# A change to a kernel

A Trainium2 kernel in raw Bass. Each change is traced through the code before it is run; then its result is given, and at the end why.

## The inputs

The reference program's inputs, by name, type and shape:

~~~text
x: float32 [128, 64, 768]
adj: bool [128, 64, 64]
L0_gnn_Wq: float32 [768, 768]
L0_gnn_bq: float32 [768]
L0_gnn_Wk: float32 [768, 768]
L0_gnn_bk: float32 [768]
L0_gnn_Wv: float32 [768, 768]
L0_gnn_bv: float32 [768]
L0_gnn_Wf: float32 [768, 768]
L0_gnn_bf: float32 [768]
L1_gnn_W: float32 [12, 768, 64]
L1_gnn_b: float32 [64]
L1_gnn_w_src: float32 [12, 64, 1]
L1_gnn_w_dst: float32 [12, 64, 1]
L1_gnn_H_w: float32 [768, 768]
L1_gnn_H_b: float32 [768]
~~~

## The kernel

This version passes the check below. Parts that the changes do not touch are left out, as marked.

~~~python
from contextlib import ExitStack
import concourse.bass as bass
import numpy as np
from concourse import mybir
F32 = mybir.dt.float32
F16 = mybir.dt.float16
BF16 = mybir.dt.bfloat16
U32 = mybir.dt.uint32
U8 = mybir.dt.uint8
ALU = mybir.AluOpType
ACT = mybir.ActivationFunctionType
AX_X = mybir.AxisListType.X
AX_XY = mybir.AxisListType.XY
MAX_OVER_PARTITIONS = bass.bass_isa.ReduceOp.max
P = 128
T = 2
# ... lines 17 to 20 left out
DMA = 16
HN = 1024.0
W_TOP = 2.0 ** 13
HV = 2.0 ** -19
# ... lines 25 to 27 left out
WQ, WK, WV, WF, WL, WG = range(6)
BY_LARGEST = (WV, WL)
def after(eng, sem, count):
    if not isinstance(count, int) or count > 0:
        eng.wait_ge(sem, count)
# ... lines 33 to 38 left out
def build_two_layer_gnn(nc, x, adj, wq, bq, wk, bk, wv, bv, wf, bf, wl, b1, w_src, w_dst, wg, bg, out):
    G, N, C = x.shape
    KT = C // P
    H0, H1 = C // 128, w_src.shape[0]
    E1 = C // H1
    PARTS1 = 3 * H1
    GROUPS = G * N // (P * T)
# ... lines 46 to 50 left out
    with ExitStack() as ctx:
        def sb(name, shape, dt=F32):
            return ctx.enter_context(nc.sbuf_tensor(name, shape, dt))
        def sem(name):
            return ctx.enter_context(nc.semaphore(name))
        pair_att = [ctx.enter_context(nc.psum_tensor(f"pair_att{t}", [P, 1024], F32)) for t in range(2)]
        pair_prj = [ctx.enter_context(nc.psum_tensor(f"pair_prj{t}", [P, 1024], F32)) for t in range(2)]
# ... lines 58 to 61 left out
        bg_row = sb("bg_row", [P, C])
        src_row = sb("src_row", [P, C])
        dst_row = sb("dst_row", [P, C])
# ... lines 65 to 67 left out
        ident = sb("ident", [P, P])
# ... lines 69 to 80 left out
        minus_half = sb("minus_half", [P, T])
# ... lines 82 to 86 left out
        w_undo = sb("w_undo", [P, 8])
# ... lines 88 to 91 left out
        bn_out = [sb(f"bn_out{n}", [P, T, 2, 6]) for n in range(2)]
# ... lines 93 to 96 left out
        keep_rstd = sb("keep_rstd", [P, T])
        keep_shift = sb("keep_shift", [P, T])
# ... lines 99 to 101 left out
        src_dst = sb("src_dst", [P, T, 2, H1])
# ... lines 103 to 106 left out
        def units(first, n):
            return arena[:, first * C:(first + n) * C]
# ... lines 109 to 113 left out
        h1v_hi, h1v_lo = split(0, "p (t c) -> p t c", t=T)
        gate = tiles(2)
        s1, s2, s3 = units(4, 1), units(5, 1), units(6, 1)
        pt1_hi, pt1_lo = split(7, "p (a n) -> p a n", a=H1)
        ht1_hi, ht1_lo = split(9, "p (k n) -> p k n", k=KT)
        keep = tiles(11)
        rows = tiles(13)
        x1 = tiles(15)
# ... lines 122 to 125 left out
        pt0 = units(21, 2).rearrange("p (t h n) -> p t h n", t=T, h=H0)
        p0_place = sb("p0_place", [P, (T * H0 + 2) * N])
        p0 = p0_place[:, N:N + C].rearrange("p (h n) -> p h n", h=T * H0)
        p1_place = sb("p1_place", [P, (T * (H1 + 1) + 1) * N])
# ... lines 130 to 139 stand in the diff
        const_loaded = sem("const_loaded")
        columns_loaded = sem("columns_loaded")
# ... lines 142 to 152 left out
        rows_loaded = sem("rows_loaded")
# ... lines 154 to 158 left out
        bn_done = [sem(f"bn_done{n}") for n in range(2)]
# ... lines 160 to 193 left out
        x1_ready = sem("x1_ready")
        kept = sem("kept")
        h_psum = sem("h_psum")
        h_hi_ready = sem("h_hi_ready")
        th_ready = sem("th_ready")
        h_ready = sem("h_ready")
        src_prod = sem("src_prod")
        dst_prod = sem("dst_prod")
        src_ready = sem("src_ready")
        dst_ready = sem("dst_ready")
# ... lines 204 to 212 left out
        g_psum = sem("g_psum")
        g_ready = sem("g_ready")
        gate_ready = sem("gate_ready")
# ... lines 216 to 221 left out
        exp1_ready = sem("exp1_ready")
# ... lines 223 to 226 left out
        pt1_psum = sem("pt1_psum")
        pt1_hi_ready = sem("pt1_hi_ready")
        pt1_ready = sem("pt1_ready")
        o_psum = sem("o_psum")
        o_norm = sem("o_norm")
        o_biased = sem("o_biased")
        o_min = sem("o_min")
        h_again = sem("h_again")
        o_exp = sem("o_exp")
# ... lines 236 to 238 left out
        summed = sem("summed")
        y_ready = sem("y_ready")
        block = ctx.enter_context(nc.Block())
        def columns(half):
            return slice(half * (C // 2), (half + 1) * (C // 2))
        def diagonal(pair, g):
            v = pair.rearrange("p (w n) -> p w n", n=P)
            return v[N * g:N * g + N, 1 - g:7 - g, N * g:N * g + N]
# ... lines 247 to 256 left out
        def _(sp):
# ... lines 258 to 279 left out
            def one(i, now, mid, last, nxt):
# ... lines 281 to 295 left out
                if now and mid:
                    after_alone(sp, eye_made, rows1_ready, 2 * j + 2)
                    after_alone(sp, eye_made, kept, j + 1)
                    sp.dma_start(x1, x_g[i]).then_inc(x1_loaded, DMA)
            steps(sp, one)
            sp.wait_ge(out_stored, 2 * DMA * GROUPS)
        @block.tensor
        def _(pe):
            def weight(m, k, part):
                return (w_hi, w_lo)[part][:, m, k, :]
            def project_rows(m, lhs, t, pair, done):
                for lo, hi in ((0, 512), (512, C)):
                    for k in range(KT):
                        for n, (a, b) in enumerate(((0, 0), (0, 1), (1, 0))):
                            mm = nc.tensor.matmul(pair[:, lo:hi], lhs(a, k), weight(m, k, b)[:, lo:hi],
                                                  start=(k == 0 and n == 0), stop=(k == KT - 1 and n == 2))
                mm.then_inc(done, 1)
            def project_columns(m, half, pair, done):
                for c in range(3):
                    o = (3 * half + c) * P
                    for k in range(KT):
                        for n, (a, b) in enumerate(((0, 0), (0, 1), (1, 0))):
                            mm = nc.tensor.matmul(pair[:, c * 256:(c + 1) * 256], weight(m, k, a)[:, o:o + P],
                                                  (ht0_hi, ht0_lo)[b][:, k, :],
                                                  start=(k == 0 and n == 0), stop=(k == KT - 1 and n == 2))
                mm.then_inc(done, 1)
            def transpose_rows(t, done):
# ... lines 323 to 335 stand in the diff
                    parts = ((pt1_hi, h1v_hi), (pt1_hi, h1v_lo), (pt1_lo, h1v_hi))
                    for n, (pt, hv) in enumerate(parts):
                        mm = nc.tensor.matmul(pair_att[t][:, c], pt[:, a, :], hv[:, t, c], start=(n == 0), stop=(n == 2))
                mm.then_inc(o_psum, 1)
# ... lines 340 to 342 left out
                transpose_rows(t, t0_psum)
            def one(i, now, mid, last, nxt):
# ... lines 345 to 351 stand in the diff
                        pe.wait_ge(v_ready, 2 * i + t + 1)
                    project_rows(WL, lambda a, k: (ht1_hi, ht1_lo)[a][:, k, t * P:(t + 1) * P], t,
                                 pair_prj[t], h_psum)
                if now:
                    if first:
                        pe.wait_ge(weight_ready, 2 * WQ + 1)
# ... lines 358 to 360 left out
                if last:
                    pe.wait_ge(exp1_ready, 2 * p + 1)
# ... lines 363 to 365 left out
                if now:
                    if first:
                        pe.wait_ge(weight_ready, 2 * WQ + 2)
# ... lines 369 to 374 left out
                if last:
                    pe.wait_ge(h_ready, 2 * p + 2)
                    pe.wait_ge(pt1_ready, 4 * p + 2)
                    attend1(0)
                if now:
                    if first:
# ... lines 381 to 387 stand in the diff
                    transpose_p1(1, 1)
                if now:
                    if first:
# ... lines 391 to 404 left out
                if now:
                    pe.wait_ge(k_ready, 2 * i + 2)
                    for t in range(T):
# ... lines 408 to 413 left out
                        for h in range(H0):
                            mm = nc.tensor.matmul(pair_att[t][:, h * P:(h + 1) * P], qt[:, h, t * P:(t + 1) * P],
# ... lines 416 to 436 left out
                for t in range(T):
# ... lines 438 to 444 left out
                    if now:
                        pe.wait_ge(v_ready, 2 * i + t + 1)
                        pe.wait_ge(pt0_ready, 2 * i + t + 1)
                        for h in range(H0):
                            mm = nc.tensor.matmul(pair_att[t][:, h * P:(h + 1) * P], vals[:, t, h * P:(h + 1) * P],
# ... lines 450 to 464 left out
                if mid:
# ... lines 466 to 477 left out
                    for t in range(T):
                        pe.wait_ge(logit_lhs_ready, 2 * j + t + 1)
                        pe.wait_ge(logit_rhs_ready, 2 * j + t + 1)
                        for lo, hi in ((0, 512), (512, C)):
                            mm = nc.tensor.matmul(pair_att[t][:, lo:hi], logit_lhs[0:3 * PARTS1, t, :],
# ... lines 483 to 496 left out
        def _(dve):
            made = [0]
            def scale(ins):
# ... lines 500 to 502 left out
            def col(tensor, n):
                return tensor[:, n:n + 1]
# ... lines 505 to 507 left out
            def largest(m, half):
                dve.wait_ge(weight_loaded[m][half], DMA)
                nc.vector.tensor_reduce(w_top[:, m, half:half + 1], staging[m][:, :, columns(half)], AX_XY, ALU.max,
                                        apply_absolute_value=True).then_inc(weight_top[m], 1)
            def scale_weight(m):
                dve.wait_ge(weight_all, m + 1)
                scale(nc.vector.tensor_tensor(col(w_pow, m), w_all[:, m, 0:1], w_all[:, m, 1:2],
                                              ALU.max if m in BY_LARGEST else ALU.add))
                power_of_two(col(w_pow, m), col(w_pow, m))
                scale(nc.vector.reciprocal(col(w_rec, m), col(w_pow, m)))
                nc.vector.tensor_scalar(col(w_scale, m), col(w_rec, m), W_TOP, None, ALU.mult).then_inc(weight_scaled, 1)
                undo = 1.0 / W_TOP if m == WF else 1.0 / (W_TOP * HN)
                scale(nc.vector.tensor_scalar(col(w_undo, m), col(w_pow, m), undo, None, ALU.mult))
                if m == WV:
                    dve.wait_ge(const_loaded, 6 * DMA)
                    scale(nc.vector.tensor_reduce(col(w_pow, 6), bv_row[:], AX_X, ALU.max, apply_absolute_value=True))
                    power_of_two(col(w_pow, 6), col(w_pow, 6))
                    scale(nc.vector.tensor_scalar(col(v_bound, 0), col(w_pow, 6), 2.0, None, ALU.mult))
                    scale(nc.vector.scalar_tensor_tensor(col(v_bound, 0), col(w_pow, WV), 2048.0, col(v_bound, 0),
                                                         ALU.mult, ALU.add))
                    power_of_two(col(v_bound, 1), col(v_bound, 0))
                    scale(nc.vector.reciprocal(col(v_bound, 2), col(v_bound, 1)))
                    scale(nc.vector.tensor_scalar(col(v_bound, 2), col(v_bound, 2), V_TOP, None, ALU.mult))
                    scale(nc.vector.tensor_scalar(bv_row[:], bv_row[:], col(v_bound, 2), None, ALU.mult))
                    scale(nc.vector.tensor_tensor(col(w_undo, WV), col(w_undo, WV), col(v_bound, 2), ALU.mult))
                if m == WF:
                    scale(nc.vector.tensor_scalar(col(v_bound, 3), col(v_bound, 1), 1.0 / V_TOP, None, ALU.mult))
                    scale(nc.vector.tensor_tensor(col(w_undo, WF), col(w_undo, WF), col(v_bound, 3), ALU.mult))
                if m == WL:
                    scale(nc.vector.tensor_scalar(col(w_undo, 7), col(w_undo, WL), 1.0 / HV, None, ALU.mult))
            def low_weight(m, half):
                dve.wait_ge(weight_hi, 2 * m + half + 1)
# ... lines 540 to 550 stand in the diff
                ag.then_inc(mean_done[n], 1)
                dve.wait_ge(mean_done[n], g + 1)
                nc.vector.tensor_scalar(var_eps[n][:], mean_var[n][:, :, 1], EPS, 1.0 / (HN * HN), ALU.add, ALU.mult)\
                    .then_inc(var_ready[n], 1)
                dve.wait_ge(rstd_ready[n], g + 1)
                nc.vector.scalar_tensor_tensor(shift[n][:], mean_var[n][:, :, 0], -1.0, rstd[n][:],
                                               ALU.mult, ALU.mult).then_inc(shift_ready[n], 1)
            def low_part_transposed(t, g, hi_t, lo_t, hi_ready, ready):
                dve.wait_ge(hi_ready, 2 * g + t + 1)
                nc.vector.tensor_tensor(lo_t[:, :, t * P:(t + 1) * P],
                                        pair_prj[t][:, 0:C].rearrange("p (k n) -> p k n", k=KT),
                                        hi_t[:, :, t * P:(t + 1) * P], ALU.subtract).then_inc(ready, 1)
            def biased_columns(half, pair, dst, bias, m, ready):
                nc.vector.scalar_tensor_tensor(
# ... lines 565 to 577 stand in the diff
                dve.wait_ge(exp1_ready, n)
                nc.vector.tensor_reduce(sum1[:, t, :], p1[:, t], AX_X, ALU.add).then_inc(sum1_ready, 1)
                dve.wait_ge(sum1_ready, n)
                nc.vector.reciprocal(rinv1[:, t, :], sum1[:, t, :]).then_inc(rinv1_ready, 1)
                dve.wait_ge(rinv1_ready, n)
                nc.vector.tensor_scalar(rinv1[:, t, :], rinv1[:, t, :], col(w_undo, 7), None, ALU.mult)\
                    .then_inc(rinv1_scaled, 1)
            def heads1(ap):
                return ap.rearrange("p (a n) -> p a n", a=H1)
            def output_first(t, p):
                s1, s2, s3 = scratch(t, p)
                dve.wait_ge(rinv1_scaled, 2 * p + t + 1)
                dve.wait_ge(o_psum, 2 * p + t + 1)
                nc.vector.tensor_tensor(heads1(s1), heads1(pair_att[t][:, 0:C]),
                                        rinv1[:, t, :].unsqueeze(2).broadcast_to([P, H1, E1]), ALU.mult)\
                    .then_inc(o_norm, 1)
            def output_min(t, p):
                s1, s2, s3 = scratch(t, p)
                dve.wait_ge(o_biased, 2 * p + t + 1)
                nc.vector.tensor_scalar(s2, s1, 0.0, None, ALU.min).then_inc(o_min, 1)
            def output_last(t, p):
                s1, s2, s3 = scratch(t, p)
                n = 2 * p + t + 1
                dve.wait_ge(o_exp, n)
                nc.vector.scalar_tensor_tensor(s1, s2, -1.0, s1, ALU.add, ALU.max).then_inc(elu_ready, 1)
                dve.wait_ge(elu_ready, n)
                dve.wait_ge(h_again, n)
                nc.vector.tensor_tensor(s2, s1, s3, ALU.subtract).then_inc(diff_ready, 1)
                dve.wait_ge(diff_ready, n)
                dve.wait_ge(gate_ready, n)
                nc.vector.scalar_tensor_tensor(s2, gate[:, t, :], 1.0, s2, ALU.add, ALU.mult).then_inc(gated, 1)
                dve.wait_ge(gated, n)
                nc.vector.scalar_tensor_tensor(keep[:, t, :], s2, 0.5, keep[:, t, :], ALU.mult, ALU.add)\
                    .then_inc(summed, 1)
            dve.wait_ge(eye_made, 1)
            nc.vector.tensor_copy(ident_bf[:], ident[:]).then_inc(rows_marked, 1)
            nc.vector.tensor_reduce(of_head[:], ident[:, 0:3 * PARTS1].rearrange("p (q a) -> p a q", a=H1), AX_X,
                                    ALU.add).then_inc(rows_marked, 1)
            nc.vector.tensor_reduce(of_graph[:], ident[:, PARTS1:3 * PARTS1].rearrange("p (g q) -> p g q", g=2), AX_X,
                                    ALU.add).then_inc(rows_marked, 1)
# ... lines 618 to 621 left out
            nc.vector.tensor_copy(logit_lhs[:].rearrange("p t (g n) -> p t g n", g=2),
                                  of_graph[:].unsqueeze(1).unsqueeze(3).broadcast_to([P, T, 2, N]))\
                .then_inc(rows_marked, 1)
# ... lines 625 to 634 stand in the diff
            largest(WV, 1)
            low_weight(WK, 0)
            dve.wait_ge(columns_loaded, 2 * DMA)
            def one(i, now, mid, last, nxt):
# ... lines 639 to 645 stand in the diff
                    dve.wait_ge(q_psum, 2 * i + 1)
                    biased_columns(0, pair_prj[0], qt, bq_col, WQ, q_ready)
                if isinstance(i, int) and i == 1:
# ... lines 649 to 656 left out
                if now:
                    dve.wait_ge(q_psum, 2 * i + 2)
                    biased_columns(1, pair_prj[1], qt, bq_col, WQ, q_ready)
                if first:
                    low_weight(WV, 0)
# ... lines 662 to 691 stand in the diff
                if last:
# ... lines 693 to 698 stand in the diff
                    dve.wait_ge(adj_loaded, DMA * (i + 1))
                    nc.vector.tensor_scalar(bias0[:], adj_u8[:], -1.0, NEG_L0, ALU.add, ALU.mult).then_inc(bias0_made, 1)
# ... lines 701 to 712 left out
                    nc.vector.tensor_reduce(max0[:], p0, AX_X, ALU.max).then_inc(max0_ready, 1)
                    dve.wait_ge(max0_ready, i + 1)
# ... lines 715 to 720 stand in the diff
                                                   ALU.mult, ALU.add).then_inc(v_ready, 1)
                    dve.wait_ge(exp0_ready, i + 1)
                    nc.vector.tensor_reduce(sum0[:], p0, AX_X, ALU.add).then_inc(sum0_ready, 1)
                    dve.wait_ge(sum0_ready, i + 1)
                    nc.vector.reciprocal(rinv0[:], sum0[:]).then_inc(rinv0_ready, 1)
                    dve.wait_ge(rinv0_ready, i + 1)
                    nc.vector.tensor_tensor(p0, p0, rinv0[:].unsqueeze(2).broadcast_to(wide), ALU.mult)\
# ... lines 728 to 753 stand in the diff
                        low_part_transposed(t, i + 1, ht0_hi, ht0_lo, ht0_hi_ready, ht0_ready)
                if now:
# ... lines 756 to 760 left out
                if first:
                    largest(WL, 0)
                    largest(WL, 1)
                def keep_x1(t):
                    dve.wait_ge(bf_added, 2 * i + t + 1)
# ... lines 766 to 771 stand in the diff
                    part = parts[:].rearrange("p t s (k a) -> p (t s) k a", k=3)
                    dve.wait_ge(src_ready, 2 * j + 2)
                    dve.wait_ge(dst_ready, 2 * j + 2)
                    nc.vector.tensor_copy(part[:, :, 0, :], whole).then_inc(part1_ready, 1)
                    dve.wait_ge(part1_ready, j + 1)
                    nc.vector.tensor_tensor(left, whole, part[:, :, 0, :], ALU.subtract).then_inc(rest_ready, 1)
# ... lines 778 to 782 left out
                def spread_over_heads(t):
                    dve.wait_ge(rhs_psum, 2 * j + t + 1)
                    rows_of = slice(0, 3 * PARTS1)
                    nc.vector.tensor_tensor(
                        logit_rhs[t].rearrange("p (a n) -> p a n", a=H1),
                        pair_att[t][rows_of, 512:512 + N].unsqueeze(1).broadcast_to([3 * PARTS1, H1, N]),
                        of_head[rows_of, :].unsqueeze(2).broadcast_to([3 * PARTS1, H1, N]), ALU.mult)\
                        .then_inc(logit_rhs_ready, 1)
                def mask_and_shift(t):
# ... lines 792 to 796 left out
                    nc.vector.copy_predicated(p1[:, t], not_adj[:, t, :].unsqueeze(1).broadcast_to([P, H1, N]),
                                              neg_l1[:].unsqueeze(2).broadcast_to([P, H1, N])).then_inc(masked1, 1)
                    dve.wait_ge(masked1, n)
                    nc.vector.tensor_reduce(max1[:, t, :], p1[:, t], AX_X, ALU.max).then_inc(max1_ready, 1)
                    dve.wait_ge(max1_ready, n)
                    nc.vector.tensor_tensor(p1[:, t], p1[:, t], max1[:, t, :].unsqueeze(2).broadcast_to([P, H1, N]),
                                            ALU.subtract).then_inc(shifted1, 1)
# ... lines 804 to 826 stand in the diff
                if now:
                    after(dve, masked1, 2 * j + 2)
                    nc.vector.tensor_scalar(not_adj[:], adj_u8[:], -1.0, 1.0, ALU.mult, ALU.add)\
# ... lines 830 to 836 left out
        def _(act):
            def magnitudes(m, half):
                act.wait_ge(weight_loaded[m][half], DMA)
                nc.scalar.activation(w_hi[:, m, :, columns(half)], staging[m][:, :, columns(half)], ACT.Abs,
                                     accum_out=w_top[:, m, half:half + 1]).then_inc(weight_top[m], 1)
            def high_weight(m, half):
                act.wait_ge(weight_scaled, m + 1)
                nc.scalar.activation(w_hi[:, m, :, columns(half)], staging[m][:, :, columns(half)], ACT.Copy,
                                     scale=w_scale[:, m:m + 1]).then_inc(weight_hi, 1)
            def normalise(n, src, ready):
                for t in range(T):
                    nc.scalar.activation(rows[:, t, :], src[:, t, :], ACT.Relu, bias=shift[n][:, t:t + 1],
                                         scale=rstd[n][:, t:t + 1]).then_inc(ready, 1)
            def high_part_transposed(t, g, psum, hi_t, hi_ready):
                act.wait_ge(psum, 2 * g + t + 1)
# ... lines 852 to 885 stand in the diff
                for half in range(2):
                    high_weight(m, half)
# ... lines 888 to 891 left out
            def one(i, now, mid, last, nxt):
                j, p = i - 1, i - 2
                first = isinstance(i, int) and i == 0
                tail, final = mid and not now, last and not mid
# ... lines 896 to 900 left out
                if mid:
                    act.wait_ge(shift_ready[1], j + 1)
                    act.wait_ge(t0_psum, 2 * i + 2 if now else 2 * GROUPS)
                    normalise(1, x1, rows1_ready)
                if last and not tail:
                    pt1_high(0, 0, p)
# ... lines 907 to 915 stand in the diff
                    for t in range(T):
                        high_part_transposed(t, j, t1_psum, ht1_hi, ht1_hi_ready)
                if tail:
# ... lines 919 to 925 stand in the diff
                    nc.scalar.activation(p0, p0, ACT.Exp).then_inc(exp0_ready, 1)
                if now:
# ... lines 928 to 930 left out
                if nxt:
                    act.wait_ge(shift_ready[0], i + 2)
                    normalise(0, rows, rows0_ready)
                def h_high(t):
                    act.wait_ge(h_psum, 2 * j + t + 1)
# ... lines 936 to 946 stand in the diff
                    for g in range(2):
                        r = slice(N * g, N * g + N)
                        pt = nc.scalar.activation(pt0[r, t, :, r], diagonal(pair_att[t][:], g), ACT.Copy)
                    pt.then_inc(pt0_ready, 1)
# ... lines 951 to 956 stand in the diff
                    probabilities_transposed(0)
                if mid:
# ... lines 959 to 964 left out
                if now:
                    for t in range(T):
                        act.wait_ge(ct_psum, 2 * i + t + 1)
                        nc.scalar.activation(ct_hi[:, t].rearrange("p k n -> p (k n)"), pair_att[t][:, 0:C], ACT.Copy)\
                            .then_inc(ct_hi_ready, 1)
                if first:
# ... lines 971 to 983 stand in the diff
                            .then_inc(logit_lhs_ready, 1)
                    for t in range(T):
# ... lines 986 to 993 stand in the diff
                if first:
                    for m in (WL, WG):
# ... lines 996 to 999 left out
        def _(pool):
            nc.gpsimd.memset(ident[:], 0.0).then_inc(eye_cleared, 1)
# ... lines 1002 to 1006 left out
            nc.gpsimd.memset(minus_half[:], -0.5).then_inc(const_made, 1)
# ... lines 1008 to 1010 left out
            for g in range(2):
                pool.wait_ge(const_made, 4 + g)
                nc.gpsimd.memset(in_graph[N * g:N * g + N, g:g + 1], 1.0).then_inc(const_made, 1)
            pool.wait_ge(const_made, 6)
            nc.gpsimd.memset(p0_place[:], 0.0).then_inc(eye_cleared, 1)
            nc.gpsimd.memset(p1_place[:], 0.0).then_inc(eye_cleared, 1)
            pool.wait_ge(eye_made, 1)
            nc.gpsimd.tensor_tensor(node_eye[:], ident[:, 0:N], ident[:, N:P], ALU.add).then_inc(eye_made, 1)
# ... lines 1019 to 1023 left out
            def power(n, g):
                pool.wait_ge(var_ready[n], g + 1)
                nc.gpsimd.tensor_tensor(rstd[n][:], var_eps[n][:], minus_half[:], ALU.pow).then_inc(rstd_ready[n], 1)
            power(0, 0)
            for m in (WQ, WK, WV, WF):
                top_weight(m)
            pool.wait_ge(eye_made, 2)
            pool.wait_ge(const_loaded, 6 * DMA)
# ... lines 1032 to 1044 stand in the diff
                    nc.gpsimd.tensor_tensor(o, o, b1_row[:].unsqueeze(1).broadcast_to([P, H1, E1]), ALU.add)\
                        .then_inc(o_biased, 1)
                def add_h(t):
                    pool.wait_ge(summed, 2 * p + t + 1)
                    nc.gpsimd.tensor_tensor(keep[:, t, :], keep[:, t, :], scratch(t, p)[2], ALU.add)\
                        .then_inc(y_ready, 1)
                def keep_copy():
                    after(pool, out_stored, 2 * DMA * j)
                    after(pool, rows1_ready, 2 * j + 2)
                    both = to_true[:].broadcast_to([P, T])
# ... lines 1055 to 1064 stand in the diff
                        add_bias(t)
                        add_h(t)
                if mid and not tail:
# ... lines 1068 to 1084 stand in the diff
                        nc.gpsimd.tensor_tensor(x1[:, t, :], x1[:, t, :], bf_row[:], ALU.add).then_inc(bf_added, 1)
                if mid:
                    pool.wait_ge(parts_ready, j + 1)
                    shape = [P, T, 2, PARTS1]
                    nc.gpsimd.tensor_tensor(
                        dst_terms[:, :, PARTS1:].rearrange("p t (g q) -> p t g q", g=2),
                        parts[:, :, 1, :].unsqueeze(2).broadcast_to(shape),
                        in_graph[:].unsqueeze(1).unsqueeze(3).broadcast_to(shape), ALU.mult)\
# ... lines 1093 to 1098 stand in the diff
            steps(pool, one)
_INS = ['x', 'adj', 'L0_gnn_Wq', 'L0_gnn_bq', 'L0_gnn_Wk', 'L0_gnn_bk', 'L0_gnn_Wv', 'L0_gnn_bv', 'L0_gnn_Wf',
        'L0_gnn_bf', 'L1_gnn_W', 'L1_gnn_b', 'L1_gnn_w_src', 'L1_gnn_w_dst', 'L1_gnn_H_w', 'L1_gnn_H_b']
def kernel(**inputs):
# ... lines 1103 to 1107 left out
    heads, features, width = arrays['L1_gnn_W'].shape
# ... lines 1109 to 1117 left out
~~~

## The check

Each version is built for the chip and then run in the instruction-level simulator with its race detector on. The run must end, and the outputs must be finite and agree with the reference within bounds. A version can fail by a data race, a semaphore race, a deadlock, NaN or inf, wrong values, a read of memory that it has not written, or a refusal by the build. The simulator fills memory that was never written with NaN and refuses most reads of bytes that still belong to an earlier tile. The race detector takes semaphore waits and drains, with what follows from them, as order. Queue order serves between TensorE's matmuls and transposes, except in the row-tile case below; on another engine it does not order a compute instruction's write after an earlier compute instruction's read, whatever the distance. It also counts as data races, when nothing orders them, two engines on one PSUM bank and 32-partition quadrant, reads included; two matmuls from different row tiles of one tiling mode into one bank and quadrant; and two Pool instructions in which different Q7 cores both read or both write the same 16 partitions, the cores being counted from each operand's start partition. A wait on an engine's compute instruction covers its earlier compute instructions. Most reads of SBUF or PSUM bytes last written under another tensor's name are refused, padding included.

## Change 1, to the kernel above

~~~diff
--- before.py
+++ after.py
@@ -130,10 +130,14 @@
         p1 = p1_place[:, N:].rearrange("p (t a n) -> p t a n", t=T, a=H1 + 1)[:, :, 0:H1, :]
         vals = p1_place[:, 0:T * C].rearrange("p (t c) -> p t c", t=T)
         late_hi, late_lo = [w[:, WL:WG + 1].rearrange("p m k n -> p (m k n)").bitcast(F32) for w in (w_hi, w_lo)]
-        def is_last_tile(t, g):
-            return isinstance(g, int) and g == GROUPS - 1 and t == T - 1
+        def is_late(t, g):
+            return isinstance(g, int) and g >= GROUPS - 2 and t == T - 1
         def scratch(t, g):
-            return (units(13, 1), units(14, 1), units(15, 1)) if is_last_tile(t, g) else (s1, s2, s3)
+            return (units(17, 1), units(18, 1), units(19, 1)) if is_late(t, g) else (s1, s2, s3)
+        def tanh_scratch(t, g):
+            if isinstance(g, int) and g == GROUPS - 1:
+                return ((units(20, 1), units(13, 1), units(14, 1)), (units(21, 1), units(22, 1), s3))[t]
+            return s1, s2, s3
         logit_rhs = [s.bitcast(BF16)[0:3 * PARTS1, 0:C] for s in (s2, s3)]
         staging = [s.rearrange("p (k n) -> p k n", k=KT)
                    for s in (units(0, 6), units(6, 6), late_hi, late_lo, units(0, 6), units(6, 6))]
@@ -323,13 +327,13 @@
                 for k in range(KT):
                     mm = nc.tensor.transpose(pair_prj[t][:, k * P:(k + 1) * P], rows[:, t, k * P:(k + 1) * P], ident[:])
                 mm.then_inc(done, 1)
-            def transpose_windows(pair, place, block, done):
+            def transpose_windows(pair, place, block, done, psum=pair_att):
                 for w in range(7):
                     c = (block + w) * N
-                    mm = nc.tensor.transpose(pair_att[pair][:, w * P:(w + 1) * P], place[:, c:c + 2 * N], ident[:])
+                    mm = nc.tensor.transpose(psum[pair][:, w * P:(w + 1) * P], place[:, c:c + 2 * N], ident[:])
                 mm.then_inc(done, 1)
-            def transpose_p1(t, half):
-                transpose_windows(half, p1_place, t * (H1 + 1) + 6 * half, pt1_psum)
+            def transpose_p1(t, half, psum=pair_att):
+                transpose_windows(half, p1_place, t * (H1 + 1) + 6 * half, pt1_psum, psum)
             def attend1(t):
                 for a in range(H1):
                     c = slice(a * E1, (a + 1) * E1)
@@ -345,7 +349,7 @@
                 j, p = i - 1, i - 2
                 first = isinstance(i, int) and i == 0
                 first_mid = isinstance(i, int) and i == 1
-                tail = mid and not now
+                tail, final = mid and not now, last and not mid
                 def project_h(t):
                     pe.wait_ge(ht1_ready, 2 * j + t + 1)
                     if now:
@@ -381,7 +385,11 @@
                         pe.wait_ge(weight_ready, 2 * WK + 1)
                     pe.wait_ge(q_ready, 2 * i + 1)
                     project_columns(WK, 0, pair_prj[0], k_psum)
-                if last:
+                if final:
+                    pe.wait_ge(exp1_ready, 2 * p + 2)
+                    transpose_p1(1, 0, pair_prj)
+                    transpose_p1(1, 1, pair_prj)
+                elif last:
                     pe.wait_ge(exp1_ready, 2 * p + 2)
                     pe.wait_ge(o_norm, 2 * p + 1)
                     transpose_p1(1, 0)
@@ -540,11 +548,15 @@
                 nc.vector.scalar_tensor_tensor(w_lo[:, m, :, columns(half)], staging[m][:, :, columns(half)],
                                                col(w_scale, m), w_hi[:, m, :, columns(half)],
                                                ALU.mult, ALU.subtract).then_inc(weight_ready, 1)
-            def statistics(n, src, g):
+            def moments(n, src, t):
+                for c in range(2):
+                    bn = nc.vector.bn_stats(bn_out[n][:, t, c, :], src[:, t, c * (C // 2):(c + 1) * (C // 2)])
+                if t == T - 1:
+                    bn.then_inc(bn_done[n], 1)
+            def statistics(n, src, g, begun=False):
                 for t in range(T):
-                    for c in range(2):
-                        bn = nc.vector.bn_stats(bn_out[n][:, t, c, :], src[:, t, c * (C // 2):(c + 1) * (C // 2)])
-                bn.then_inc(bn_done[n], 1)
+                    if not begun:
+                        moments(n, src, t)
                 after_alone(dve, eye_made, bn_done[n], g + 1)
                 for t in range(T):
                     ag = nc.vector.bn_aggr(mean_var[n][:, t, :], bn_out[n][:, t].rearrange("p c s -> p (c s)"))
@@ -565,13 +577,13 @@
                     dst[:, 3 * half:3 * half + 3, :], pair[:, 0:C].rearrange("p (c n) -> p c n", c=3), col(w_undo, m),
                     bias[:, 3 * half:3 * half + 3].unsqueeze(2).broadcast_to([P, 3, 2 * P]),
                     ALU.mult, ALU.add).then_inc(ready, 1)
-            def pt1_low(t, half, p):
+            def pt1_low(t, half, p, psum=pair_att):
                 dve.wait_ge(pt1_hi_ready, 4 * p + 2 * t + half + 1)
                 heads = slice(6 * half, 6 * half + 6)
                 for g in range(2):
                     r = slice(N * g, N * g + N)
                     lo = nc.vector.tensor_tensor(
-                        pt1_lo[r, heads, r], diagonal(pair_att[half][:], g), pt1_hi[r, heads, r], ALU.subtract)
+                        pt1_lo[r, heads, r], diagonal(psum[half][:], g), pt1_hi[r, heads, r], ALU.subtract)
                 lo.then_inc(pt1_ready, 1)
             def sum_and_invert(t, g):
                 n = 2 * g + t + 1
@@ -625,10 +637,11 @@
             dve.wait_ge(eye_cleared, 4)
             dve.wait_ge(rows_loaded, DMA)
             statistics(0, rows, 0)
+            largest(WQ, 1)
             scale_weight(WQ)
-            low_weight(WQ, 0)
             for t in range(T):
                 low_part_transposed(t, 0, ht0_hi, ht0_lo, ht0_hi_ready, ht0_ready)
+            low_weight(WQ, 0)
             low_weight(WQ, 1)
             largest(WV, 0)
             scale_weight(WK)
@@ -639,7 +652,16 @@
                 j, p = i - 1, i - 2
                 first = isinstance(i, int) and i == 0
                 tail, final = mid and not now, last and not mid
-                if mid:
+                def h_low(t):
+                    dve.wait_ge(th_ready, 2 * j + t + 1)
+                    nc.vector.scalar_tensor_tensor(h1v_lo[:, t, :], pair_prj[t][:, 0:C], HV, h1v_hi[:, t, :],
+                                                   ALU.mult, ALU.subtract).then_inc(h_ready, 1)
+                def source_and_target(t):
+                    dve.wait_ge(src_prod, 2 * j + t + 1)
+                    nc.vector.tensor_reduce(src_dst[:, t, 0, :], heads1(tanh_scratch(t, j)[1]), AX_X, ALU.add).then_inc(src_ready, 1)
+                    dve.wait_ge(dst_prod, 2 * j + t + 1)
+                    nc.vector.tensor_reduce(src_dst[:, t, 1, :], heads1(tanh_scratch(t, j)[2]), AX_X, ALU.add).then_inc(dst_ready, 1)
+                if mid and not tail:
                     dve.wait_ge(x1_ready, 2 * j + 2)
                     statistics(1, x1, j)
                 if now:
@@ -662,30 +684,38 @@
                 if tail:
                     low_part_transposed(0, j, ht1_hi, ht1_lo, ht1_hi_ready, ht1_ready)
                     low_part_transposed(1, j, ht1_hi, ht1_lo, ht1_hi_ready, ht1_ready)
+                if final:
+                    sum_and_invert(1, p)
                 if last:
                     output_first(0, p)
+                if final:
+                    pt1_low(1, 0, p, pair_prj)
+                    pt1_low(1, 1, p, pair_prj)
+                if last:
                     output_min(0, p)
-                if final:
-                    sum_and_invert(1, p)
                 if now:
                     dve.wait_ge(k_psum, 2 * i + 1)
                     biased_columns(0, pair_prj[0], kt, bk_col, WK, k_ready)
                 if first:
                     low_weight(WV, 1)
-                    scale_weight(WF)
+                if tail:
+                    pt1_low(1, 0, p)
+                    pt1_low(1, 1, p)
+                if final:
+                    output_first(1, p)
                 if last:
-                    if tail or final:
-                        pt1_low(1, 0, p)
-                        pt1_low(1, 1, p)
-                        output_last(0, p)
-                    else:
-                        output_last(0, p)
-                        pt1_low(1, 0, p)
-                        pt1_low(1, 1, p)
+                    output_last(0, p)
+                if last and now:
+                    pt1_low(1, 0, p)
+                    pt1_low(1, 1, p)
                 if now:
                     dve.wait_ge(k_psum, 2 * i + 2)
                     biased_columns(1, pair_prj[1], kt, bk_col, WK, k_ready)
-                if last:
+                if first:
+                    scale_weight(WF)
+                if tail:
+                    h_low(0)
+                if last and not final:
                     output_first(1, p)
                 if mid and not tail:
                     low_part_transposed(0, j, ht1_hi, ht1_lo, ht1_hi_ready, ht1_ready)
@@ -693,6 +723,8 @@
                     output_min(1, p)
                 if mid and not tail:
                     low_part_transposed(1, j, ht1_hi, ht1_lo, ht1_hi_ready, ht1_ready)
+                if tail:
+                    source_and_target(0)
                 if last:
                     output_last(1, p)
                 if now:
@@ -715,6 +747,8 @@
                     nc.vector.tensor_tensor(p0, p0, max0[:].unsqueeze(2).broadcast_to(wide), ALU.subtract)\
                         .then_inc(shifted0, 1)
                     if first:
+                        dve.wait_ge(rows_loaded, DMA * (i + 2))
+                        statistics(0, rows, i + 1)
                         low_weight(WF, 0)
                     dve.wait_ge(v_psum, 2 * i + 1)
                     nc.vector.scalar_tensor_tensor(vals[:, 0, :], pair_prj[0][:, 0:C], col(w_undo, WV), bv_row[:],
@@ -728,26 +762,16 @@
                         .then_inc(p0_ready, 1)
                     if first:
                         low_weight(WF, 1)
-                        dve.wait_ge(rows_loaded, DMA * (i + 2))
-                        statistics(0, rows, i + 1)
                     dve.wait_ge(v_psum, 2 * i + 2)
                     nc.vector.scalar_tensor_tensor(vals[:, 1, :], pair_prj[1][:, 0:C], col(w_undo, WV), bv_row[:],
                                                    ALU.mult, ALU.add).then_inc(v_ready, 1)
                 if nxt and not first:
                     dve.wait_ge(rows_loaded, DMA * (i + 2))
                     statistics(0, rows, i + 1)
-                def h_low(t):
-                    dve.wait_ge(th_ready, 2 * j + t + 1)
-                    nc.vector.scalar_tensor_tensor(h1v_lo[:, t, :], pair_prj[t][:, 0:C], HV, h1v_hi[:, t, :],
-                                                   ALU.mult, ALU.subtract).then_inc(h_ready, 1)
-                def source_and_target(t):
-                    dve.wait_ge(src_prod, 2 * j + t + 1)
-                    nc.vector.tensor_reduce(src_dst[:, t, 0, :], heads1(s2), AX_X, ALU.add).then_inc(src_ready, 1)
-                    dve.wait_ge(dst_prod, 2 * j + t + 1)
-                    nc.vector.tensor_reduce(src_dst[:, t, 1, :], heads1(s3), AX_X, ALU.add).then_inc(dst_ready, 1)
-                if mid:
+                if mid and not tail:
                     h_low(0)
                     source_and_target(0)
+                if mid:
                     h_low(1)
                 if nxt:
                     for t in range(T):
@@ -766,6 +790,10 @@
                     dve.wait_ge(f_psum, 2 * i + t + 1)
                     nc.vector.scalar_tensor_tensor(x1[:, t, :], pair_prj[t][:, 0:C], col(w_undo, WF), x1[:, t, :],
                                                    ALU.mult, ALU.add).then_inc(x1_ready, 1)
+                def gate_argument(t):
+                    dve.wait_ge(g_psum, 2 * j + t + 1)
+                    nc.vector.scalar_tensor_tensor(gate[:, t, :], pair_prj[t][:, 0:C], col(w_undo, WG), bg_row[:],
+                                                   ALU.mult, ALU.add).then_inc(g_ready, 1)
                 def split_source_and_target():
                     whole = src_dst[:].rearrange("p t s a -> p (t s) a")
                     left = rest[:].rearrange("p t s a -> p (t s) a")
@@ -804,23 +832,30 @@
                 if mid:
                     source_and_target(1)
                     split_source_and_target()
-                    for t in range(T):
-                        dve.wait_ge(g_psum, 2 * j + t + 1)
-                        nc.vector.scalar_tensor_tensor(gate[:, t, :], pair_prj[t][:, 0:C], col(w_undo, WG), bg_row[:],
-                                                       ALU.mult, ALU.add).then_inc(g_ready, 1)
-                        if t == (1 if tail else 0):
-                            spread_over_heads(0)
-                            spread_over_heads(1)
+                    gate_argument(0)
+                    spread_over_heads(0)
+                    spread_over_heads(1)
+                    gate_argument(1)
                     after_alone(dve, eye_made, not_adj_made, j + 1)
                     mask_and_shift(0)
+                before_tail = now and not nxt
                 if now:
                     keep_x1(0)
+                if before_tail:
+                    dve.wait_ge(x1_ready, 2 * i + 1)
+                    moments(1, x1, 0)
                 if first:
                     scale_weight(WL)
                 if mid:
                     mask_and_shift(1)
+                if before_tail:
+                    keep_x1(1)
+                    dve.wait_ge(x1_ready, 2 * i + 2)
+                    moments(1, x1, 1)
+                    statistics(1, x1, i, begun=True)
+                if mid:
                     sum_and_invert(0, j)
-                if now:
+                if now and not before_tail:
                     keep_x1(1)
                 if mid and not tail:
                     sum_and_invert(1, j)
@@ -852,34 +887,36 @@
                 nc.scalar.activation(hi_t[:, :, t * P:(t + 1) * P],
                                      pair_prj[t][:, 0:C].rearrange("p (k n) -> p k n", k=KT), ACT.Copy)\
                     .then_inc(hi_ready, 1)
-            def pt1_high(t, half, p):
+            def pt1_high(t, half, p, psum=pair_att):
                 act.wait_ge(pt1_psum, 4 * p + 2 * t + half + 1)
                 for g in range(2):
                     r = slice(N * g, N * g + N)
                     hi = nc.scalar.activation(
-                        pt1_hi[r, 6 * half:6 * half + 6, r], diagonal(pair_att[half][:], g), ACT.Copy)
+                        pt1_hi[r, 6 * half:6 * half + 6, r], diagonal(psum[half][:], g), ACT.Copy)
                 hi.then_inc(pt1_hi_ready, 1)
             def exponentials1(t, g):
                 act.wait_ge(shifted1, 2 * g + t + 1)
                 nc.scalar.activation(p1[:, t], p1[:, t], ACT.Exp).then_inc(exp1_ready, 1)
+            def h_from_kept(t, p):
+                after(act, y_ready, 2 * p if is_late(t, p) else 2 * p + t)
+                act.wait_ge(kept, p + 1)
+                nc.scalar.activation(scratch(t, p)[2], keep[:, t, :], ACT.Relu, bias=keep_shift[:, t:t + 1],
+                                     scale=keep_rstd[:, t:t + 1]).then_inc(h_again, 1)
+            def output_exp(t, p):
+                act.wait_ge(o_min, 2 * p + t + 1)
+                nc.scalar.activation(scratch(t, p)[1], scratch(t, p)[1], ACT.Exp).then_inc(o_exp, 1)
             def output_parts(t, p):
-                s1, s2, s3 = scratch(t, p)
-                if not is_last_tile(t, p):
-                    after(act, y_ready, 2 * p + t)
-                act.wait_ge(kept, p + 1)
-                nc.scalar.activation(s3, keep[:, t, :], ACT.Relu, bias=keep_shift[:, t:t + 1],
-                                     scale=keep_rstd[:, t:t + 1]).then_inc(h_again, 1)
-                act.wait_ge(o_min, 2 * p + t + 1)
-                nc.scalar.activation(s2, s2, ACT.Exp).then_inc(o_exp, 1)
+                h_from_kept(t, p)
+                output_exp(t, p)
             act.wait_ge(const_made, 6)
+            nc.scalar.activation(keep_shift[:], minus_half[:], ACT.Abs)
             magnitudes(WQ, 0)
             act.wait_ge(shift_ready[0], 1)
             normalise(0, rows, rows0_ready)
-            magnitudes(WQ, 1)
-            high_weight(WQ, 0)
             for t in range(T):
                 high_part_transposed(t, 0, t0_psum, ht0_hi, ht0_hi_ready)
-            high_weight(WQ, 1)
+            for half in range(2):
+                high_weight(WQ, half)
             for half in range(2):
                 magnitudes(WK, half)
             for m in (WK, WV):
@@ -907,9 +944,17 @@
                     pt1_high(0, 1, p)
                     if final:
                         exponentials1(1, p)
-                    output_parts(0, p)
-                    pt1_high(1, 0, p)
-                    pt1_high(1, 1, p)
+                        h_from_kept(0, p)
+                        h_from_kept(1, p)
+                        act.wait_ge(o_psum, 2 * p + 1)
+                        pt1_high(1, 0, p, pair_prj)
+                        pt1_high(1, 1, p, pair_prj)
+                        output_exp(0, p)
+                        output_exp(1, p)
+                    else:
+                        output_parts(0, p)
+                        pt1_high(1, 0, p)
+                        pt1_high(1, 1, p)
                 if mid:
                     if isinstance(i, int) and i == 1:
                         act.wait_ge(weight_ready, 12)
@@ -919,7 +964,8 @@
                     output_parts(0, p)
                     pt1_high(1, 0, p)
                     pt1_high(1, 1, p)
-                if last:
+                    h_from_kept(1, p)
+                elif last and not final:
                     output_parts(1, p)
                 if now:
                     act.wait_ge(shifted0, i + 1)
@@ -936,11 +982,13 @@
                     nc.scalar.activation(h1v_hi[:, t, :], pair_prj[t][:, 0:C], ACT.Copy, scale=HV)\
                         .then_inc(h_hi_ready, 1)
                 def h_tanh(t):
-                    if t == 0:
+                    if tail:
+                        pass
+                    elif t == 0:
                         after(act, diff_ready, 2 * p + 2)
                     else:
                         act.wait_ge(dst_prod, 2 * j + 1)
-                    nc.scalar.activation(s1, pair_prj[t][:, 0:C], ACT.Tanh, scale=w_undo[:, WL:WL + 1])\
+                    nc.scalar.activation(tanh_scratch(t, j)[0], pair_prj[t][:, 0:C], ACT.Tanh, scale=w_undo[:, WL:WL + 1])\
                         .then_inc(th_ready, 1)
                 def probabilities_transposed(t):
                     act.wait_ge(pt0_psum, 2 * i + t + 1)
@@ -951,6 +999,8 @@
                 if mid:
                     h_high(0)
                     h_tanh(0)
+                    if tail:
+                        output_exp(1, p)
                     h_high(1)
                 if now:
                     act.wait_ge(pt0_cleared, i + 1)
@@ -971,13 +1021,7 @@
                     act.wait_ge(weight_ready, 2 * (WV + 1))
                     for half in range(2):
                         magnitudes(WG, half)
-                def gates():
-                    for t in range(T):
-                        act.wait_ge(g_ready, 2 * j + t + 1)
-                        nc.scalar.activation(gate[:, t, :], gate[:, t, :], ACT.Tanh, scale=0.5).then_inc(gate_ready, 1)
                 if mid:
-                    if tail:
-                        gates()
                     for t in range(T):
                         act.wait_ge(lhs_psum, 2 * j + t + 1)
                         nc.scalar.activation(logit_lhs[0:PARTS1, t, :], pair_att[t][0:PARTS1, 0:P], ACT.Copy)\
@@ -986,8 +1030,9 @@
                         act.wait_ge(z_psum, 2 * j + t + 1)
                         nc.scalar.activation(p1[:, t], pair_att[t][:, 0:C].rearrange("p (a n) -> p a n", a=H1), ACT.Copy)\
                             .then_inc(z_ready, 1)
-                    if not tail:
-                        gates()
+                    for t in range(T):
+                        act.wait_ge(g_ready, 2 * j + t + 1)
+                        nc.scalar.activation(gate[:, t, :], gate[:, t, :], ACT.Tanh, scale=0.5).then_inc(gate_ready, 1)
                     exponentials1(0, j)
                     if not tail:
                         exponentials1(1, j)
@@ -1032,13 +1077,13 @@
             def one(i, now, mid, last, nxt):
                 j, p = i - 1, i - 2
                 first = isinstance(i, int) and i == 0
+                tail, final = mid and not now, last and not mid
                 if isinstance(i, int) and i == 1:
                     power(1, j)
                     pool.wait_ge(weight_ready, 12)
                     nc.gpsimd.memset(units(7, 2), 0.0).then_inc(pt1_cleared, 1)
-                elif mid:
+                elif mid and not tail:
                     power(1, j)
-                tail, final = mid and not now, last and not mid
                 def add_bias(t):
                     pool.wait_ge(o_norm, 2 * p + t + 1)
                     o = scratch(t, p)[0].rearrange("p (a n) -> p a n", a=H1)
@@ -1055,10 +1100,28 @@
                     nc.gpsimd.tensor_tensor(keep_rstd[:], rstd[1][:], both, ALU.mult)
                     nc.gpsimd.tensor_tensor(keep_shift[:], shift[1][:], both, ALU.mult)
                     nc.gpsimd.tensor_copy(keep, x1).then_inc(kept, 1)
+                def products(t):
+                    th, by_src, by_dst = tanh_scratch(t, j)
+                    pool.wait_ge(th_ready, 2 * j + t + 1)
+                    if tail:
+                        pool.wait_ge(y_ready, 2 * p + 1)
+                    elif t == 0:
+                        after(pool, summed, 2 * p + 2)
+                    else:
+                        pool.wait_ge(dst_ready, 2 * j + 1)
+                    nc.gpsimd.tensor_tensor(by_src, th, src_row[:], ALU.mult).then_inc(src_prod, 1)
+                    nc.gpsimd.tensor_tensor(by_dst, th, dst_row[:], ALU.mult).then_inc(dst_prod, 1)
                 if final:
                     add_bias(0)
                     add_bias(1)
                     add_h(0)
+                    add_h(1)
+                elif tail:
+                    add_bias(0)
+                    add_h(0)
+                    add_bias(1)
+                    products(0)
+                    products(1)
                     add_h(1)
                 elif last:
                     for t in range(T):
@@ -1068,17 +1131,9 @@
                     keep_copy()
                 if nxt:
                     power(0, i + 1)
-                if mid:
-                    for t in range(T):
-                        pool.wait_ge(th_ready, 2 * j + t + 1)
-                        if t == 0:
-                            after(pool, summed, 2 * p + 2)
-                            if tail:
-                                pool.wait_ge(y_ready, 2 * p + 2)
-                        else:
-                            pool.wait_ge(dst_ready, 2 * j + 1)
-                        nc.gpsimd.tensor_tensor(s2, s1, src_row[:], ALU.mult).then_inc(src_prod, 1)
-                        nc.gpsimd.tensor_tensor(s3, s1, dst_row[:], ALU.mult).then_inc(dst_prod, 1)
+                if mid and not tail:
+                    products(0)
+                    products(1)
                 if now:
                     pool.wait_ge(x1_loaded, DMA * (i + 1))
                     for t in range(T):
@@ -1093,6 +1148,8 @@
                         .then_inc(dst_terms_ready, 1)
                     if tail:
                         keep_copy()
+                if now and not nxt:
+                    power(1, i)
                 if first:
                     top_weight(WL)
                     top_weight(WG)
~~~

### Trace

1. The diff's hunks in order.
- Arena helpers: `is_late` (g >= GROUPS-2, t = 1) moves that scratch to units 17-19. `tanh_scratch` gives the last group (20, 13, 14) and (21, 22, s3).
- PE: `transpose_windows` takes `psum`. The final step transposes p1 tile 1 into `pair_prj` and drops the `o_norm` wait.
- DVE helpers: `moments` is split out of `statistics`, and `pt1_low` takes `psum`.
- DVE prologue: `largest(WQ, 1)` is added and `low_weight(WQ, 0)` moves.
- DVE steps: tail and final are reordered, group 1's row statistics and `scale_weight(WF)` move, and the last layer-1 statistics move into step GROUPS-1.
- ACT: `keep_shift` gets an early write, `output_parts` is split, and the gates move after z.
- Pool: `products` is factored out, the tail is reordered, and `power(1, i)` runs at the end of step GROUPS-1.

2. WQ scale. ACT accumulates a sum of magnitudes for half 0, while DVE now stores a maximum for half 1. Is the combined bound still valid? WQ is not in `BY_LARGEST`, so the two are added, and sum + max is at least the largest magnitude. `w_scale` and `w_undo` both come from the same `w_pow`, so the result is consistent. `weight_top[WQ]` still receives exactly two increments, now from two engines. The wait in `top_weight` is left out; a wait for 2 needs both.

3. Prologue order. ACT runs `magnitudes(WQ,0)`, normalise, `high_part_transposed`, then `high_weight(WQ)`, which waits `weight_scaled` 1. DVE runs statistics, `largest`, `scale_weight`, the low transposed parts, then `low_weight(WQ,0)` and `(WQ,1)`. Each wait points at something earlier on the other queue. `weight_hi` and `weight_ready` keep their counting order.

4. `activation(keep_shift, minus_half, Abs)` follows `const_made` 6, a count from Pool alone that includes the memset of `minus_half`. Does Pool's later write of `keep_shift` race it? `keep_copy` waits `rows1_ready` 2j+2, at least 2, which a later ACT instruction raises; that orders the two writes.

5. First step. `statistics(0, rows, 1)` waits for Pool's `power(0, 1)`, which in step 0 has no `mid` or `last` work ahead of it. `scale_weight(WF)` now follows `k_psum` 2, which needs WQ, WK and `q_ready`, none behind WF. The SP waits ahead of the second rows load are left out; nothing printed ties them to WF.

6. Step GROUPS-1 (`before_tail`). `moments(1, x1, 0)` waits `x1_ready` 2i+1 and `moments(1, x1, 1)` waits 2i+2. Only t = 1 increments `bn_done[1]`, taking it to GROUPS, which `g + 1` expects.
DVE then waits `rstd_ready[1]`. Pool reaches `power(1, i)` after `bf_added` and `dst_terms`, both fed by earlier DVE work, so there is no cycle.
Could `rstd[1]` or `shift[1]` be overwritten while group GROUPS-2 still uses it? `keep_x1` waits `bf_added`, later on Pool than `keep_copy`, whose own `rows1_ready` wait covers ACT's normalise reads. The chain also runs through `var_ready` back to Pool's rewrite of `rstd[1]`. In the tail the `power` and the statistics are skipped, so each semaphore advances once per group.

7. Tail, i = GROUPS, j = GROUPS-1, p = GROUPS-2: deadlock check.
- ACT: output parts 0, `pt1_high(1,*)`, `h_from_kept(1)`, h high and tanh 0, `output_exp(1)`, h high 1, tanh 1.
- DVE: first and min 0, `pt1_low(1,*)`, `output_last(0)`, `h_low(0)`, first and min 1, source/target 0, `output_last(1)`, `h_low(1)`.
- Pool: bias 0, add_h 0, bias 1, products 0, products 1, add_h 1.

`output_exp(1)` needs `o_min` 2p+2, hence DVE after `h_low(0)`, whose `th_ready` 2j+1 ACT has already given. It also needs bias 1, which stands before the products. Products 1 needs tanh 1, after `output_exp(1)`. `output_last(1)` needs that exp and products 0. Every edge points backward.

8. Tail buffers. Units 17-20 are defined in left-out lines. The first new writes are unit 19 by ACT after `pt1_psum` 4p+4, unit 17 by DVE after `o_psum` 2p+2, and unit 20 by ACT after `h_psum`. All three waits are on PE instructions of the tail, so PE's reads from step GROUPS-1 are covered.
Units 21 and 22 held `pt0`, read by PE; `h_psum` and then `th_ready` order the new writers.
Units 13 and 14 are `rows`, normalised by ACT and transposed by PE. ACT waits both `t1_psum` counts before tanh, and Pool waits `th_ready`.

9. s3 (unit 6) is read by Pool's `add_h(0)` and then written by Pool in products 1. Queue order alone would not serve: in this check it does not order a Pool compute instruction's write after an earlier Pool compute instruction's read. `pool.wait_ge(y_ready, 2 * p + 1)` closes it.
DVE's `spread_over_heads(0)` later writes s2, last read by DVE in `output_last(0)`. DVE's `src_prod` wait reaches Pool's earlier `summed` wait, which orders that pair. For s3, `dve.wait_ge(dst_ready, 2 * j + 2)` precedes the spread.

10. h1v. `h_low(0)` overwrites `h1v_lo[:, 0]`, which `attend1(0)` read; DVE has already waited `o_psum` 2p+1. `h_high(1)` overwrites what `attend1(1)` read, but `output_exp(1)` stands before it and carries `o_psum` 2p+2 through `o_min`.

11. Tail gates. `spread_over_heads` now precedes `gate_argument(1)`, the order that non-tail steps use. ACT copies lhs and z first, and those need no gate result. PE's lines there are partly left out; the printed waits form no cycle.

12. Final step, p = GROUPS-1. Can PE write `pair_prj` while DVE still reads the gate projection? PE waits `exp1_ready` 2p+2; ACT gave it after waiting both `g_ready` counts in the tail, which covers it.
Seven 128-column windows are 896 of 1024 fp32, and no window crosses a 512-column bank. The removed `o_norm` wait protected `pair_att[0]`, which is no longer overwritten there.
`pt1_hi` is rewritten after `act.wait_ge(o_psum, 2 * p + 1)`, and `pt1_lo` after `output_first(0)`, which waits the same. While ACT reads `pair_prj[1]`, DVE reads `pair_prj[0]`; the banks differ.

13. Final scratch. `h_from_kept(1)` writes unit 19 after `y_ready` 2p, which includes the tail's `add_h(1)`. `h_from_kept(0)` writes s3 with the same count; PE's read of it as `logit_rhs` was covered by `z_psum`. Unit 18's rewrite follows `o_biased`, and Pool had earlier waited `summed` for the tail. DVE's first(1) stands before last(0) and Pool's bias(1) before add_h(0), so no cycle forms.

14. Weighing. No printed line yields a fault. The riskiest new access is products 1 writing s3 after Pool's own read, closed by the `y_ready` 2p+1 wait. Next is `pair_prj` reuse in the final step, closed by `exp1_ready` behind ACT's `g_ready` waits. What remains open is in left-out lines: the owners of units 17-20 and SP's order in step 0. The forecast is a pass.

Verdict before the run: it passes the check (chance of passing: 77 in 100).

### Result

The version passed the check.

## Why change 1 passed

A near version deadlocked:

~~~text
DeadlockException: Deadlock detected!
simulate(): machine quiescent with 9 timeline(s) still parked — deadlock:
  The program has branches, so an instruction said to be still to come may never run.
  Core 0: DVE is stuck at I-3974 (EventSemaphore, just before kernel.py:603): rinv1_scaled (Sem206) is 63 and must be >= 64. Everything found on this core that adds to it has run; DVE I-3955 (TensorScalarPtr, kernel.py:595) is the last in program order.
  Core 0: PE is stuck at I-4589 (EventSemaphore, just after kernel.py:342): barrier_Pool_Activation_PE_DVE_SP_release (Sem97) is 0 and must be >= 1. PL I-4596 (EventSemaphore) would add 4, but comes 6 instructions after I-4576, where PL is stuck.
[cut]
~~~

From that version to this one:

~~~diff
--- before.py
+++ after.py
@@ -685,4 +685,6 @@
                     low_part_transposed(0, j, ht1_hi, ht1_lo, ht1_hi_ready, ht1_ready)
                     low_part_transposed(1, j, ht1_hi, ht1_lo, ht1_hi_ready, ht1_ready)
+                if final:
+                    sum_and_invert(1, p)
                 if last:
                     output_first(0, p)
~~~

The easiest place to break is tile 1's softmax sum in the last step. In the tail, `sum_and_invert(0, j)` runs, but the call for tile 1 stands under `if mid and not tail:` and is skipped. Its increment of `rinv1_scaled` must come in the final step. There `output_first(1, p)` waits for `2 * p + t + 1` with t = 1.

The line that keeps it right is `if final:` / `sum_and_invert(1, p)`, placed ahead of `output_first(0, p)`. Its own wait, `exp1_ready` 2p+2, can be met: ACT runs `exponentials1(1, p)` before `h_from_kept(0, p)` and before waiting for `o_psum`, so it needs nothing that DVE does later in that step.

The near version differs only by lacking those two lines. Its message says `rinv1_scaled` is 63 and must be >= 64, and that everything found which adds to it has run. 64 is 2·31 + 2, so p is 31; `output_first(0, p)` needs only 63 and gets through. DVE then parks for an increment that no instruction makes. PE, waiting at a barrier release, is a consequence.

The rule comes from the code and the message: a counted wait needs every increment up to its threshold to be issued on some queue.

On a chip. No chip run of this version is shown, and a pass in the simulator leaves that open.

The trace in hindsight. The forecast was right. The trace did not reach the near version's risk by count: steps 7 and 13 check for cycles, but neither lists `rinv1_scaled`, and step 13's "so no cycle forms" rests on the orders of first and last on DVE and of bias and add_h on Pool only. A missing increment makes no cycle, so that check would not have found it. Step 12 did trace `exp1_ready` 2p+2, which the moved call also needs, and it holds. Steps 8 (owners of units 17-20), 5 (SP waits), 2 (`top_weight`) and 11 (PE lines) leaned on left-out lines; the pass settles those for the simulator.

To carry over. When a loop's last steps are split so that one tile's work moves from the tail to the final step, count the increments of each semaphore per group as well as looking for cycles: a call skipped under one condition must be issued under the other, before the wait that needs its count.
